# A change to a kernel

A Trainium2 kernel in Tile for eight cores. Each change is traced through the code before it is run; then its result is given, and at the end why.

## The inputs

From the reference program:

~~~python
kernel_name = 'mk_cond_resid_d1_seqx_r2_e96b3f'
_drawn_inputs = setup_float32
def setup_float32(seed: int=0):
    np.random.seed(seed)
    _w = jnp.asarray
    def _rec_inputs():
        import jax
        import jax.numpy as jnp
        _rk = jax.random.key(0)
        x = -0.0003929 + 0.9999 * jax.random.normal(jax.random.fold_in(_rk, 1), (128, 128, 512), jnp.float32)
        _lenS = 128 - jax.random.randint(jax.random.fold_in(_rk, 7), (128,), 0, max(1, 128 // 4) + 1, jnp.int32)
        _lenS2 = 128 - jax.random.randint(jax.random.fold_in(_rk, 8), (128,), 0, max(1, 128 // 4) + 1, jnp.int32)
        cond_2048 = 0.00782532 + 1.00527 * jax.random.normal(jax.random.fold_in(_rk, 11), (128, 1024), jnp.float32)
        return (x, cond_2048)
    x, cond_2048 = _rec_inputs()
    def _L0_cond_setup():
        import jax, jax.numpy as jnp
        import numpy as np
        B, S, D_MODEL, D_INNER, D_STATE = (4, 2048, 512, 1024, 16)
        key = jax.random.key(0)
        ks = jax.random.split(key, 12)
        inp = {'x': jax.random.normal(ks[0], (B, S, D_MODEL), jnp.float32), 't_emb': jax.random.normal(ks[1], (B, D_INNER), jnp.float32), 'W_in': jax.random.normal(ks[2], (2 * D_INNER, D_MODEL), jnp.float32) * 0.02, 'W_conv': jax.random.normal(ks[3], (D_INNER, 1, 4), jnp.float32) * 0.1, 'b_conv': jnp.zeros((D_INNER,), jnp.float32), 'ln_g': jnp.ones((D_INNER,), jnp.float32), 'ln_b': jnp.zeros((D_INNER,), jnp.float32), 'W_xproj': jax.random.normal(ks[4], (3 * D_STATE, D_INNER), jnp.float32) * 0.02, 'W_dt': jax.random.normal(ks[5], (D_STATE, D_STATE), jnp.float32) * 0.01, 'b_dt': jax.random.uniform(ks[6], (D_STATE,), jnp.float32) * 0.1, 'A_log': jax.random.normal(ks[7], (D_STATE,), jnp.float32) * 0.1, 'D': jnp.ones((D_INNER,), jnp.float32) * 0.1, 'W_out': jax.random.normal(ks[8], (D_MODEL, D_INNER), jnp.float32) * 0.02}
        return inp
    _L0_cond_all = _L0_cond_setup()
    _L0_cond_in = {k: v for k, v in _L0_cond_all.items() if k in ('W_in', 'W_conv', 'b_conv', 'ln_g', 'ln_b', 'W_xproj', 'W_dt', 'b_dt', 'A_log', 'D', 'W_out')}
    del _L0_cond_all
    return {'x': x, 'cond_2048': cond_2048, 'L0_cond_W_in': _L0_cond_in['W_in'], 'L0_cond_W_conv': _L0_cond_in['W_conv'], 'L0_cond_b_conv': _L0_cond_in['b_conv'], 'L0_cond_ln_g': _L0_cond_in['ln_g'], 'L0_cond_ln_b': _L0_cond_in['ln_b'], 'L0_cond_W_xproj': _L0_cond_in['W_xproj'], 'L0_cond_W_dt': _L0_cond_in['W_dt'], 'L0_cond_b_dt': _L0_cond_in['b_dt'], 'L0_cond_A_log': _L0_cond_in['A_log'], 'L0_cond_D': _L0_cond_in['D'], 'L0_cond_W_out': _L0_cond_in['W_out']}
def setup_float32(seed=0):
    import zlib
    import numpy as np
    out = dict(_drawn_inputs(seed))
    spreads = {'L0_cond_b_conv': (0.0, 0.1),
     'L0_cond_ln_g': (1.0, 0.2),
     'L0_cond_ln_b': (0.0, 0.1),
     'L0_cond_D': (0.10000000149011612, 0.6)}
    factors = {'L0_cond_W_dt': 34.564, 'L0_cond_b_dt': 27.367, 'L0_cond_A_log': 8.0}
    for name, (base, spread) in spreads.items():
        noise = np.random.default_rng([zlib.crc32(name.encode()), seed]).standard_normal(out[name].shape)
        drawn = base * np.exp(spread * noise) if base else spread * noise
        out[name] = jnp.asarray(drawn.astype(out[name].dtype))
    for name, factor in factors.items():
        out[name] = (out[name] * factor).astype(out[name].dtype)
    return out
def setup_inputs():
    return {k: jnp.asarray(v).astype(jnp.bfloat16) for k, v in setup_float32(0).items()}
~~~

## The kernel

This version passes the check below.

~~~python
from contextlib import ExitStack
import ml_dtypes
import numpy as np
import concourse.bass as bass
from concourse import mybir
from concourse.dve_ops import TENSOR_ADD_SAT
F32 = mybir.dt.float32
F16 = mybir.dt.float16
BF16 = mybir.dt.bfloat16
ACT = mybir.ActivationFunctionType
ALU = mybir.AluOpType
NB = 16
S = 128
DM = 512
DI = 1024
TB = 16
NK = S // TB
PREFIX = "L0_cond_"
def input_shard_spec():
    eight = ("core_a", "core_b", "hbm")
    return {"x": (eight, None, None), "cond_2048": (eight, None)}
def _constants():
    p = np.arange(128)
    j, tq, b = p // 32, (p // 8) % 4, p % 8
    t = tq * 4 + j
    dp = np.zeros((128, 4, 128), np.float16)
    for s in range(4):
        dp[(p + 32 * s) % 128, s, p] = 1
    pi = np.zeros((128, 128), np.float32)
    pi[p, t * 8 + b] = 1
    m48 = np.zeros((128, 48), np.float32)
    m48[:32, :32] = np.eye(32)
    rep = np.zeros((128, 128), np.float32)
    rep[p[:16], :] = (np.arange(128)[None, :] % 16 == np.arange(16)[:, None])
    first = [("idb", np.eye(128)), ("piT", pi.T)]
    half = [
        ("dp", dp.reshape(128, 512)),
        ("mtok", b[:, None] == np.arange(8)),
        ("rt", t[:, None] == np.arange(16)),
        ("mbd", (p // 16)[:, None] == np.arange(8)),
        ("mt4", tq[:, None] == np.arange(4)),
    ]
    brain = [
        ("pi", pi),
        ("m48", m48),
        ("rep", rep),
    ]
    return first, half, brain
def kernel(tc, ins, outs):
    nc = tc.nc
    ctx = ExitStack()
    with ctx:
        _body(ctx, tc, nc, ins, outs)
def _body(ctx, tc, nc, ins, outs):
    x, cond = ins["x"], ins["cond_2048"]
    W = {k[len(PREFIX):]: v for k, v in ins.items() if k.startswith(PREFIX)}
    out = outs[0]
    cst = ctx.enter_context(tc.sbuf_pool(name="cst", bufs=1))
    wrk = ctx.enter_context(tc.sbuf_pool(name="wrk", bufs=2))
    hp = ctx.enter_context(tc.sbuf_pool(name="hp", bufs=36))
    pu = ctx.enter_context(tc.psum_pool(name="pu", bufs=3))
    pb = ctx.enter_context(tc.psum_pool(name="pb", bufs=2))
    C = {}
    parts3 = _constants()
    def load_const(i, nm, dt, npdt, eng):
        arr = np.concatenate([np.asarray(v, np.float32) for _, v in parts3[i]], axis=1).astype(npdt)
        t_ = cst.tile(list(arr.shape), dt, name="k_" + nm)
        eng.dma_start(out=t_[:], in_=nc.inline_tensor(arr, name="c_" + nm)[:])
        o = 0
        for n, v in parts3[i]:
            C[n] = t_[:, o:o + v.shape[1]]
            o += v.shape[1]
    early = [True]
    flip = [0]
    def bank(dtype=F32):
        n = 512 if dtype == F32 else 1024
        if early[0]:
            flip[0] += 1
            if flip[0] % 5 > 1:
                return pu.tile([128, 2 * n], dtype, name="u", tag="u")[:, 0:n]
        return pb.tile([128, n], dtype, name="bank", tag="bank")[:, :]
    WT = []
    def fetch_win(r):
        wt = hp.tile([128, 2, DM], BF16, name="wt", tag="h")
        nc.sync.dma_start(out=wt[:], in_=W["W_in"][r * 128:(r + 2) * 128, :].rearrange("(a p) d -> p a d", p=128))
        WT.append((r, wt))
    ones = cst.tile([128, 128], F16, name="ones")
    nc.vector.memset(ones[:], 1.0)
    gb = cst.tile([128, DI], BF16, name="gb")
    nc.vector.memset(gb[:], 0.0)
    half = cst.tile([128, 2], F32, name="half")
    nc.vector.memset(half[:], 0.5)
    warm = cst.tile([128, 2], F32, name="warm")
    load_const(0, "ci", BF16, ml_dtypes.bfloat16, nc.sync)
    idb = C["idb"]
    wcr = cst.tile([8, 512], BF16, name="wcr")
    nc.scalar.dma_start(out=wcr[:], in_=W["W_conv"][:, :, :].rearrange("(o p) a q -> o (p a q)", p=128))
    load_const(1, "ch", F16, np.float16, nc.gpsimd)
    dp = C["dp"].rearrange("p (s n) -> p s n", s=4)
    fetch_win(0)
    xs = [wrk.tile([128, 2, DM], BF16, name="x", tag="x", bufs=4)]
    xq = x[:, :, :].rearrange("(g b) t d -> b t g d", g=2)
    for b, eng in enumerate((nc.scalar, nc.gpsimd, nc.sync, nc.scalar, nc.gpsimd, nc.sync, nc.scalar, nc.gpsimd)):
        eng.dma_start(out=xs[0][b::8, :, :], in_=xq[b, 0:TB])
    fetch_win(2)
    cnd = hp.tile([16, DI], BF16, name="cnd", tag="h")
    nc.gpsimd.dma_start(out=cnd[:], in_=cond[:, :])
    vrow = cst.tile([24, 128], BF16, name="vrow")
    for i, n in enumerate(("ln_g", "ln_b", "b_conv")):
        nc.scalar.dma_start(out=vrow[8 * i:8 * i + 8, :], in_=W[n][:].rearrange("(o p) -> o p", p=128))
    nc.scalar.activation(warm[:], half[:], ACT.Silu)
    fetch_win(4)
    fetch_win(6)
    load_const(2, "cb", BF16, ml_dtypes.bfloat16, nc.sync)
    wx = hp.tile([48, DI], BF16, name="wx", tag="h")
    nc.sync.dma_start(out=wx[:], in_=W["W_xproj"][:, :])
    nc.sync.dma_start(out=C["m48"][32:48, 32:48], in_=W["W_dt"][:, :].rearrange("a b -> b a"), allow_slow_non_contiguous=True)
    small = cst.tile([16, 2], BF16, name="small")
    nc.sync.dma_start(out=small[:, 0:1], in_=W["b_dt"][:].unsqueeze(1), allow_slow_non_contiguous=True)
    nc.sync.dma_start(out=small[:, 1:2], in_=W["A_log"][:].unsqueeze(1), allow_slow_non_contiguous=True)
    nc.gpsimd.dma_start(out=gb[16:17, :], in_=W["ln_g"][:].unsqueeze(0))
    nc.gpsimd.dma_start(out=gb[17:18, :], in_=W["ln_b"][:].unsqueeze(0))
    winT = cst.tile([128, 4, 2 * DI], BF16, name="winT")
    woutT = cst.tile([128, 8, DM], BF16, name="woutT")
    dbc = cst.tile([128, DI], BF16, name="dbc")
    nc.gpsimd.dma_start(out=dbc[:], in_=W["D"][:].partition_broadcast(128))
    xdr = [nc.dram_tensor(f"xrel{k}", [2, 128, DM], BF16) for k in range(NK)]
    def relay_x(k):
        if k < NK:
            for g in range(2):
                nc.sync.dma_start(out=xdr[k][g].rearrange("(t b) d -> b t d", b=8), in_=x[g * 8:g * 8 + 8, k * TB:(k + 1) * TB, :])
    def load_x(k):
        t_ = wrk.tile([128, 2, DM], BF16, name="x", tag="x", bufs=4)
        nc.sync.dma_start(out=t_[:], in_=xdr[k][:, :, :].rearrange("g p d -> p g d"))
        xs.append(t_)
    relay_x(1)
    wp = cst.tile([128, 8, 49], F16, name="wp")
    nc.vector.memset(wp[:], 1.0)
    zero16 = cst.tile([128, 16], F32, name="zero16")
    nc.vector.memset(zero16[:], 0.0)
    xr = cst.tile([128, 8, 2, 19, 8], F16, name="xr")
    nc.gpsimd.memset(xr[:, :, :, 0:3, :].rearrange("p c g t b -> p (c g) (t b)"), 0.0)
    NW = 2
    WYs, MSs = [], []
    for i in range(NW):
        ms = cst.tile([128, 2, 128], F16, name=f"ms{i}")
        nc.gpsimd.memset(ms[:], 0.0)
        MSs.append(ms)
        wy = cst.tile([128, 2, 16, 32], F16, name=f"wy{i}")
        nc.gpsimd.memset(wy[:], 0.0)
        WYs.append(wy)
    hzero = hp.tile([128, DI], F16, name="h", tag="h")
    nc.gpsimd.memset(hzero[:], 0.0)
    cvec = cst.tile([128, 56], F32, name="cvec")
    lng, lnb, bcv = cvec[:, 0:8], cvec[:, 8:16], cvec[:, 16:24]
    teT = cst.tile([128, 8, 2, 8], F32, name="teT")
    diagw = cst.tile([128, 8, 4, 128], F16, name="diagw")
    dg = cst.tile([128, 8, 128], F16, name="dg")
    mt4 = cst.tile([128, 4], F32, name="mt4")
    wraw = cst.tile([128, 8, 48], F16, name="wraw")
    srow = cst.tile([128, 2, 48], F32, name="srow")
    bda = cst.tile([128, 2], F32, name="bda")
    bB = hp.tile([128, 8, 128], F16, name="bB", tag="h")
    def turn_win():
        r, wt = WT.pop(0)
        pt = bank(BF16)
        for a in range(2):
            for kd in range(4):
                nc.tensor.transpose(pt[:, (kd * 2 + a) * 128:(kd * 2 + a + 1) * 128], wt[:, a, kd * 128:(kd + 1) * 128], idb)
        if early[0] and r % 4:
            nc.vector.tensor_copy(out=winT[:, :, r * 128:(r + 2) * 128], in_=pt.rearrange("p (k c) -> p k c", k=4))
        else:
            nc.scalar.copy(out=winT[:, :, r * 128:(r + 2) * 128], in_=pt.rearrange("p (k c) -> p k c", k=4))
    def warm_up():
        ps = bank()
        for _ in range(9):
            nc.tensor.matmul(ps, lhsT=ones[:], rhs=gb[:, 0:512], start=True, stop=True)
    def taps():
        pt = bank(BF16)
        for q in range(4):
            nc.tensor.transpose(pt[:, 8 * q:8 * q + 8], wcr[:].rearrange("o (p q) -> o q p", q=4)[:, q, :], idb[0:8, 0:8])
        nc.vector.tensor_copy(out=cvec[:, 24:56], in_=pt[:, 0:32])
    def diagonals(c):
        for q in range(4):
            nc.vector.tensor_scalar(out=diagw[:, c, q, :], in0=dp[:, 0, :], scalar1=cvec[:, 24 + q * 8 + c:25 + q * 8 + c], scalar2=None, op0=ALU.mult)
    def embedding():
        pt = bank(BF16)
        for c in range(8):
            nc.tensor.transpose(pt[:, 16 * c:16 * c + 16], cnd[:, c * 128:(c + 1) * 128], idb[0:16, 0:16])
        nc.vector.tensor_copy(out=teT[:].rearrange("p c g b -> p (c g b)"), in_=pt[:, 0:128])
    def vectors():
        pt = bank(BF16)
        nc.tensor.transpose(pt[:, 0:24], vrow[:], idb[0:24, 0:24])
        nc.vector.tensor_copy(out=cvec[:, 0:24], in_=pt[:, 0:24])
        nc.vector.tensor_copy(out=mt4[:], in_=C["mt4"])
        nc.gpsimd.tensor_copy(out=bB[:], in_=lnb.unsqueeze(2).to_broadcast([128, 8, 128]))
        for c in range(8):
            nc.gpsimd.tensor_tensor(out=dg[:, c, :], in0=dp[:, 0, :], in1=lng[:, c:c + 1].to_broadcast([128, 128]), op=ALU.mult)
    def project_weights():
        wps = bank()
        for c in range(8):
            nc.tensor.matmul(wps[:, c * 48:(c + 1) * 48], lhsT=wx[:, c * 128:(c + 1) * 128], rhs=C["m48"][0:48, :], start=True, stop=True)
        nc.vector.tensor_copy(out=wraw[:], in_=wps[:, 0:384].rearrange("p (c m) -> p c m", c=8))
        nc.vector.tensor_tensor(out=wp[:, :, 0:48], in0=wraw[:], in1=lng.unsqueeze(2).to_broadcast([128, 8, 48]), op=ALU.mult)
    def more_weights():
        srp = bank()
        for c in range(8):
            nc.tensor.matmul(srp[:, 0:48], lhsT=ones[:], rhs=wp[:, c, 0:48], start=(c == 0), stop=(c == 7))
        for c in range(8):
            nc.tensor.matmul(srp[:, 64:112], lhsT=bB[:, c, :], rhs=wraw[:, c, :], start=(c == 0), stop=(c == 7))
        nc.vector.tensor_copy(out=srow[:], in_=srp[:, 0:128].rearrange("p (a m) -> p a m", a=2)[:, :, 0:48])
        bap = bank()
        nc.tensor.matmul(bap[:, 0:2], lhsT=C["rep"][0:16, :], rhs=small[:], start=True, stop=True)
        nc.vector.tensor_copy(out=bda[:, 0:1], in_=bap[:, 0:1])
        nc.scalar.activation(bda[:, 1:2], bap[:, 1:2], ACT.Tanh)
        nc.vector.tensor_scalar(out=bda[:, 1:2], in0=bda[:, 1:2], scalar1=-0.01, scalar2=None, op0=ALU.mult)
    def late_weights():
        for r in range(8, 16, 2):
            fetch_win(r)
        wts = []
        for r in range(4):
            wt = hp.tile([128, DI], BF16, name="wt", tag="h")
            nc.sync.dma_start(out=wt[:], in_=W["W_out"][r * 128:(r + 1) * 128, :])
            wts.append(wt)
        for _ in range(4):
            turn_win()
            yield 0.6, 0.95, 0
        for r in range(4):
            pt = bank(BF16)
            for c in range(8):
                nc.tensor.transpose(pt[:, c * 128:(c + 1) * 128], wts[r][:, c * 128:(c + 1) * 128], idb)
            nc.scalar.copy(out=woutT[:, :, r * 128:(r + 1) * 128], in_=pt.rearrange("p (c m) -> p c m", c=8))
            yield 0.6, 0.95, 0
    ST = {}
    def front(k):
        st = ST[k] = {}
        if k:
            load_x(k)
            relay_x(k + 1)
        if k == 0:
            warm_up()
            turn_win()
            taps()
        pt = bank(BF16)
        for kd in range(4):
            for g in range(2):
                nc.tensor.transpose(pt[:, (kd * 2 + g) * 128:(kd * 2 + g + 1) * 128], xs[k][:, g, kd * 128:(kd + 1) * 128], C["piT"])
        xT = st["xT"] = wrk.tile([128, 4, 2, 128], BF16, name="xT", tag="xT", bufs=4)
        if k == 0:
            nc.vector.tensor_copy(out=xT[:].rearrange("p a b c -> p (a b c)"), in_=pt)
        else:
            nc.scalar.copy(out=xT[:].rearrange("p a b c -> p (a b c)"), in_=pt)
        if k == 0:
            diagonals(0)
            diagonals(1)
            embedding()
        if k:
            nc.gpsimd.tensor_copy(out=xr[:, :, :, 0:3, :].rearrange("p c g t b -> p (c g) (t b)"),
                                  in_=xr[:, :, :, 16:19, :].rearrange("p c g t b -> p (c g) (t b)"))
        yield 0.6, 0.95, 1.3
        xc = st["xc"] = wrk.tile([128, 8, 2, 224], F16, name="xc", tag="xc", bufs=2)
        def conv(cp):
            ps = bank()
            for a in range(2):
                c = cp * 2 + a
                for g in range(2):
                    for q in range(4):
                        nc.tensor.matmul(ps[:, a * 256 + g * 128:a * 256 + (g + 1) * 128], lhsT=diagw[:, c, q, :],
                                         rhs=xr[:, c, g, q:q + 16, :].rearrange("p (u j) b -> p j u b", j=4), start=(q == 0), stop=(q == 3))
            for a in range(2):
                c = cp * 2 + a
                nc.scalar.activation(xc[:, c, :, 96:224], ps[:, a * 256:(a + 1) * 256].rearrange("p (g n) -> p g n", g=2), ACT.Silu, bias=bcv[:, c:c + 1])
            for a in range(2):
                c = cp * 2 + a
                nc.gpsimd.tensor_copy(out=xc[:, c, :, 0:96], in_=xc[:, c, :, 128:224])
        for cp in range(4):
            if k == 0:
                if cp < 3:
                    turn_win()
                if cp == 1:
                    vectors()
            ps = bank()
            for a in range(2):
                c = cp * 2 + a
                o = ps[:, a * 256:(a + 1) * 256]
                for kd in range(4):
                    for g in range(2):
                        nc.tensor.matmul(o[:, g * 128:(g + 1) * 128], lhsT=winT[:, kd, c * 128:(c + 1) * 128], rhs=xT[:, kd, g, :].rearrange("p (j u b) -> p u j b", u=4, j=4), start=(kd == 0 and g == 0 and a == 0), stop=(kd == 3), skip_group_check=True)
                if a == 0:
                    yield -0.65, 0, 0
            dst = xr[:, cp * 2:cp * 2 + 2, :, 3:19, :].rearrange("p c g t b -> p (c g) t b")
            src = ps.rearrange("p (e t b) -> p e t b", e=4, t=16)
            emb = teT[:, cp * 2:cp * 2 + 2].rearrange("p c g b -> p (c g) b").unsqueeze(2).to_broadcast([128, 4, 16, 8])
            if early[0]:
                nc.vector.tensor_tensor(out=dst, in0=src, in1=emb, op=ALU.add)
                if k == 0 and cp < 3:
                    diagonals(2 * cp + 2)
                    diagonals(2 * cp + 3)
            else:
                nc.scalar.copy(out=dst, in_=src)
                nc.gpsimd.tensor_tensor(out=dst, in0=dst, in1=emb, op=ALU.add)
            yield 0.65, 0.5, 0.3
            if cp:
                conv(cp - 1)
                yield 1.15, 0.75, 0.3
        if k == 0:
            project_weights()
            more_weights()
        conv(3)
        yield 1.15, 0.75, 1.2
        ps = bank()
        psv = ps.rearrange("p (g n) -> p g n", g=2)
        for g in range(2):
            for c in range(8):
                nat = xc[:, c, g, 96:224]
                nc.tensor.matmul(psv[:, g, 0:128], lhsT=nat, rhs=nat, start=(c == 0 and g == 0), stop=(c == 7), skip_group_check=True)
                nc.tensor.matmul(psv[:, g, 128:177], lhsT=nat, rhs=wp[:, c, :], start=False, stop=(c == 7), skip_group_check=True)
        pr = st["pr"] = wrk.tile([128, 2, 177], F32, name="pr", tag="pr", bufs=1)
        nc.scalar.copy(out=pr[:], in_=psv[:, :, 0:177])
        yield 1.9, 0.35, 0
    def back(k):
        st = ST[k]
        xc, pr = st["xc"], st["pr"]
        e2 = wrk.tile([128, 2], F32, name="e2", tag="e2")
        for g in range(2):
            junk = wrk.tile([128, 128], F32, name="junk", tag="junk", bufs=1)
            nc.vector.tensor_tensor_reduce(out=junk[:], in0=pr[:, g, 0:128], in1=dp[:, 0, :], scale=1.0, scalar=0.0, op0=ALU.mult, op1=ALU.add, accum_out=e2[:, g:g + 1])
        sv = wrk.tile([128, 4, 2], F32, name="sv", tag="sv")
        ms = MSs[k % NW]
        nc.vector.tensor_scalar(out=sv[:, 0, :], in0=pr[:, :, 176], scalar1=-1.0 / DI, scalar2=None, op0=ALU.mult)
        nc.vector.tensor_tensor(out=sv[:, 3, :], in0=sv[:, 0, :], in1=sv[:, 0, :], op=ALU.mult)
        nc.vector.scalar_tensor_tensor(out=sv[:, 3, :], in0=e2[:], scalar=1.0 / DI, in1=sv[:, 3, :], op0=ALU.mult, op1=ALU.subtract)
        nc.vector.tensor_scalar(out=sv[:, 3, :], in0=sv[:, 3, :], scalar1=0.0, scalar2=1e-5, op0=ALU.max, op1=ALU.add)
        nc.gpsimd.tensor_tensor(out=sv[:, 1, :], in0=sv[:, 3, :], in1=half[:], op=ALU.pow)
        wide = [128, 2, 48]
        fast = early[0]
        ve = nc.vector if fast else nc.gpsimd
        q = wrk.tile(wide, F32, name="q", tag="q")
        q2 = wrk.tile(wide, F32, name="q2", tag="q2")
        ve.tensor_tensor(out=q[:], in0=srow[:, 0, :].unsqueeze(1).to_broadcast(wide), in1=sv[:, 0, :].unsqueeze(2).to_broadcast(wide), op=ALU.mult)
        ve.tensor_tensor(out=q[:], in0=q[:], in1=pr[:, :, 128:176], op=ALU.add)
        yield 0, 0, 0
        nc.vector.reciprocal(out=sv[:, 2, :], in_=sv[:, 1, :])
        nc.vector.tensor_copy(out=ms[:, :, 16:19], in_=sv[:, 0:3, :].rearrange("p a g -> p g a"))
        ve.tensor_tensor(out=q2[:], in0=srow[:, 1, :].unsqueeze(1).to_broadcast(wide), in1=sv[:, 1, :].unsqueeze(2).to_broadcast(wide), op=ALU.mult)
        ve.tensor_tensor(out=q[:], in0=q[:], in1=q2[:], op=ALU.add)
        ve.tensor_tensor(out=q[:], in0=q[:], in1=sv[:, 2, :].unsqueeze(2).to_broadcast(wide), op=ALU.mult)
        yield 0, 0, 0
        pm = bank()
        for gh in range(4):
            nc.tensor.matmul(pm[:, gh * 128:(gh + 1) * 128], lhsT=ms[:, gh // 2, :], rhs=dp[:, (4 - gh) % 4, :], start=True, stop=True)
        msT = wrk.tile([128, 512], F16, name="msT", tag="msT", bufs=1)
        nc.scalar.copy(out=msT[:], in_=pm)
        pr2 = bank()
        for gh in range(4):
            nc.tensor.matmul(pr2[:, gh:gh + 1], lhsT=dp[:, (4 - gh) % 4, :], rhs=ms[:, gh // 2, 18:19], start=True, stop=True)
        rs = wrk.tile([128, 4], F32, name="rs", tag="rs")
        nc.scalar.copy(out=rs[:], in_=pr2[:, 0:4])
        yield 0.5, 0.6, 0
        xn = st["xn"] = [wrk.tile([128, 2, 512], F16, name=f"xn{g}", tag=f"xn{g}", bufs=2) for g in range(2)]
        n2 = wrk.tile([128, 4], F32, name="n2", tag="n2")
        for gh in range(4):
            g, h = gh // 2, gh % 2
            ps = bank()
            for c4 in range(4):
                c = h * 4 + c4
                nc.tensor.matmul(ps[:, c4 * 128:(c4 + 1) * 128], lhsT=xc[:, c, g, (3 - gh) * 32:(3 - gh) * 32 + 128], rhs=dg[:, c, :], start=(c4 == 0), stop=False, skip_group_check=True)
            nc.tensor.matmul(ps, lhsT=msT[:, gh * 128:(gh + 1) * 128], rhs=gb[:, h * 512:(h + 1) * 512], start=False, stop=True, skip_group_check=True)
            nc.scalar.activation(xn[g][:, h, :], ps, ACT.Copy, scale=rs[:, gh:gh + 1])
            if gh == 1:
                yield 1.1, 1.15, 0
        for gh in range(4):
            g, h = gh // 2, gh % 2
            jk = wrk.tile([128, 512], BF16, name="jk", tag="jk", bufs=1)
            if fast:
                nc.vector.tensor_tensor_reduce(out=jk[:], in0=xn[g][:, h, :], in1=xn[g][:, h, :], scale=1.0, scalar=0.0, op0=ALU.mult, op1=ALU.add, accum_out=n2[:, gh:gh + 1])
            else:
                nc.scalar.activation(jk[:], xn[g][:, h, :], ACT.Square, accum_out=n2[:, gh:gh + 1])
            if gh == 1:
                yield 1.1, 1.75, 0
        n2b = wrk.tile([128, 4], BF16, name="n2b", tag="n2b")
        nc.scalar.copy(out=n2b[:], in_=n2[:])
        yield 0, 0, 0
        pn = bank()
        for gh in range(4):
            nc.tensor.matmul(pn[:, gh // 2:gh // 2 + 1], lhsT=dp[:, gh, :], rhs=n2b[:, gh:gh + 1], start=(gh % 2 == 0), stop=(gh % 2 == 1))
        sB = wrk.tile([128, 2], F32, name="sB", tag="sB")
        nc.scalar.copy(out=sB[:], in_=pn[:, 0:2])
        nc.gpsimd.tensor_tensor(out=sB[:], in0=sB[:], in1=half[:], op=ALU.pow)
        yield 0.15, 0.1, 0
        nc.vector.tensor_scalar(out=sB[:], in0=sB[:], scalar1=1.0, scalar2=None, op0=ALU.min)
        ve.tensor_tensor(out=q[:, :, 0:16], in0=q[:, :, 0:16], in1=sB[:].unsqueeze(2).to_broadcast([128, 2, 16]), op=ALU.mult)
        L = wrk.tile([128, 2, 3, 128], F16, name="L", tag="L", bufs=1)
        for g in range(2):
            ve.tensor_tensor(out=L[:, g, :, :].rearrange("p s (b d) -> p s b d", b=8),
                                    in0=q[:, g, :].rearrange("p (s d) -> p s d", s=3).unsqueeze(2).to_broadcast([128, 3, 8, 16]),
                                    in1=C["mtok"].unsqueeze(1).unsqueeze(3).to_broadcast([128, 3, 8, 16]), op=ALU.mult)
        yield 0, 0, 0
        yield 0, 0, 0
        sc = bank()
        scp = sc[:, 0:96].rearrange("p (g s t) -> p g s t", g=2, s=3)
        for g in range(2):
            for s_ in range(3):
                nc.tensor.matmul(scp[:, g, s_, :], lhsT=L[:, g, s_, :], rhs=C["rt"], start=True, stop=True)
        av = wrk.tile([128, 2, 16], F32, name="av", tag="av")
        nc.scalar.activation(av[:], scp[:, :, 2, :], ACT.Tanh, bias=bda[:, 0:1])
        scv = wrk.tile([128, 2, 2, 16], F32, name="scv", tag="scv")
        nc.scalar.copy(out=scv[:], in_=scp[:, :, 0:2, :])
        yield 0.2, 0.3, 0
        nc.vector.tensor_scalar(out=av[:], in0=av[:], scalar1=bda[:, 1:2], scalar2=1.0, op0=ALU.mult, op1=ALU.add)
        P = st["P"] = wrk.tile([128, 2, 16], F32, name="P", tag="P")
        for g in range(2):
            init = 1.0 if k == 0 else ST[k - 1]["P"][:, g, 15:16]
            nc.vector.tensor_tensor_scan(out=P[:, g, :], data0=av[:, g, :], data1=zero16[:], initial=init, op0=ALU.mult, op1=ALU.add)
        rP = wrk.tile([128, 2, 16], F32, name="rP", tag="rP")
        nc.vector.reciprocal(out=rP[:], in_=P[:])
        BT = wrk.tile([128, 2, 16], F32, name="BT", tag="BT")
        ve.tensor_tensor(out=BT[:], in0=scv[:, :, 0, :], in1=rP[:], op=ALU.mult)
        Lt = wrk.tile([128, 2, 224], F16, name="Lt", tag="Lt", bufs=1)
        for g in range(2):
            for lo, n, j0 in ((96, 4, 0), (0, 3, 1)):
                ve.tensor_tensor(out=Lt[:, g, lo:lo + 32 * n].rearrange("p (j u b) -> p j u b", j=n, u=4),
                                        in0=BT[:, g, :].rearrange("p (u j) -> p j u", j=4)[:, j0:j0 + n, :].unsqueeze(3).to_broadcast([128, n, 4, 8]),
                                        in1=C["mbd"].unsqueeze(1).unsqueeze(1).to_broadcast([128, n, 4, 8]), op=ALU.mult)
        hl = st["hl"] = wrk.tile([128, 2, 2, 16], F32, name="hl", tag="hl")
        ve.tensor_scalar(out=hl[:, 0], in0=rP[:], scalar1=10.0, scalar2=1.0, op0=ALU.mult, op1=ALU.mult)
        ve.tensor_scalar(out=hl[:, 1], in0=rP[:], scalar1=-10.0, scalar2=1.0, op0=ALU.mult, op1=ALU.mult)
        yield 0, 0, 0
        yield 0, 0, 0
        pw = bank()
        for gh in range(4):
            nc.tensor.matmul(pw[:, gh * 128:(gh + 1) * 128], lhsT=Lt[:, gh // 2, (3 - gh) * 32:(3 - gh) * 32 + 128], rhs=dp[:, 0, :], start=True, stop=True)
        WU = st["WU"] = wrk.tile([128, 4, 4, 128], F16, name="WU", tag="WU")
        for u in range(4):
            if fast and u % 2:
                nc.vector.tensor_scalar(out=WU[:, :, u, :], in0=pw.rearrange("p (a n) -> p a n", a=4), scalar1=mt4[:, u:u + 1], scalar2=None, op0=ALU.mult)
            else:
                nc.scalar.activation(WU[:, :, u, :], pw.rearrange("p (a n) -> p a n", a=4), ACT.Copy, scale=mt4[:, u:u + 1])
        CP = wrk.tile([128, 2, 16], F32, name="CP", tag="CP")
        ve.tensor_tensor(out=CP[:], in0=scv[:, :, 1, :], in1=P[:], op=ALU.mult)
        WY = st["WY"] = WYs[k % NW]
        for g in range(2):
            for u in range(4):
                nc.gpsimd.tensor_tensor(out=WY[:, g, u * 4:u * 4 + 4, u * 8:u * 8 + 8],
                                        in0=CP[:, g, u * 4:u * 4 + 4].unsqueeze(2).to_broadcast([128, 4, 8]),
                                        in1=C["mbd"].unsqueeze(1).to_broadcast([128, 4, 8]), op=ALU.mult)
        yield 0.5, 1.9, 0
    def inject(k, t, g):
        st = ST[k]
        u_ = pu.tile([128, DI], F32, name="u", tag="u")
        for h in range(2):
            gh = g * 2 + h
            r = 32 * ((t + gh) % 4)
            nc.tensor.matmul(u_[:, h * 512:(h + 1) * 512], lhsT=st["WU"][r:r + 32, gh, t // 4, :], rhs=st["xn"][g][r:r + 32, h, :], start=True, stop=True)
        return u_
    def burst(k, t):
        return [inject(k, t, g) for g in range(2)]
    def scan(k, t, g, u_):
        st = ST[k]
        hs = st.setdefault("h", {})
        prev = hzero if (k == 0 and t == 0) else (hs[t - 1, g] if t else ST[k - 1]["h"][TB - 1, g])
        hn = hs[t, g] = hp.tile([128, DI], F16, name="h", tag="h")
        nc.vector.custom_op(TENSOR_ADD_SAT, out=hn[:], in0=prev[:], in1=u_[:], s0=st["hl"][:, 0, g, t:t + 1], s1=st["hl"][:, 1, g, t:t + 1])
    def scan_step(k, t, us):
        for g in range(2):
            scan(k, t, g, us[g])
    def make_xd(k, g, h):
        xd = ST[k].setdefault("xd", {})
        if h == 0:
            xd[g] = wrk.tile([128, 2, 512], F16, name=f"xd{g}", tag=f"xd{g}", bufs=1)
        nc.gpsimd.tensor_tensor(out=xd[g][:, h, :], in0=ST[k]["xn"][g][:, h, :], in1=dbc[:, h * 512:(h + 1) * 512], op=ALU.mult)
    evs = [nc.dram_tensor(f"ev{i}", [8, 128, 2 * DM], BF16) for i in range(NK - 1)]
    ov = out[:, :, :].rearrange("(r g b) (k t) d -> k r g t b d", r=8, g=2, k=NK)
    ovb = out[:, :, :].rearrange("(r g b) (k t) d -> k g b t r d", r=8, g=2, k=NK)
    def y_rows(ps, k, g, h, us, first):
        st = ST[k]
        if first:
            nc.tensor.matmul(ps, lhsT=dp[:, g * 2 + h, :], rhs=st["xd"][g][:, h, :], start=True, stop=False, skip_group_check=True)
        for u in us:
            for j in range(4):
                t = u * 4 + j
                nc.tensor.matmul(ps[32 * j:32 * j + 32, :], lhsT=st["WY"][:, g, t, :], rhs=st["h"][t, g][:, h * 512:(h + 1) * 512], start=False, stop=(u == 3), skip_group_check=True)
    def phase_y(k):
        st = ST[k]
        st["yb"] = []
        for g in range(2):
            for h in range(2):
                ps = bank()
                y_rows(ps, k, g, h, (0, 1), True)
                yield -1.1, 0, 0
                y_rows(ps, k, g, h, (2, 3), False)
                yb = wrk.tile([128, 512], BF16, name="yb", tag="yb", bufs=5)
                nc.scalar.copy(out=yb[:], in_=ps)
                st["yb"].append(yb)
                yield 0.7, 0.5, 0
    def gates(k, mult):
        st = ST[k]
        st["sg"] = []
        for g in range(2):
            sg = wrk.tile([128, 2, 512], BF16, name="sg", tag="sg")
            st["sg"].append(sg)
            for h in range(2):
                ps = bank()
                for kd in range(4):
                    nc.tensor.matmul(ps, lhsT=st["xT"][:, kd, g, :], rhs=winT[:, kd, DI + h * 512:DI + (h + 1) * 512], start=(kd == 0), stop=(kd == 3))
                nc.scalar.activation(sg[:, h, :], ps, ACT.Silu)
                if mult:
                    yb = st["yb"][g * 2 + h]
                    nc.gpsimd.tensor_tensor(out=yb[:], in0=yb[:], in1=sg[:, h, :], op=ALU.mult)
                yield 1.0, 0.5, (1.3 if g and h else 0)
    def turn_z(k, g):
        st = ST[k]
        pt = bank(BF16)
        for c in range(8):
            nc.tensor.transpose(pt[:, c * 128:(c + 1) * 128], st["yb"][g * 2 + c // 4][:, (c % 4) * 128:(c % 4 + 1) * 128], C["pi"])
        zT = wrk.tile([128, 8, 128], BF16, name="zT", tag="zT")
        st.setdefault("zT", {})[g] = zT
        return pt, zT[:].rearrange("p a b -> p (a b)")
    def project(k, g, ps, cs, residual):
        if residual:
            nc.tensor.matmul(ps, lhsT=idb, rhs=xs[k][:, g, :], start=True, stop=False)
        for c in cs:
            nc.tensor.matmul(ps, lhsT=ST[k]["zT"][g][:, c, :], rhs=woutT[:, c, :], start=(c == 0 and not residual), stop=(c == 7))
    def phase3(k):
        st = ST[k]
        yield from gates(k, True)
        for g in range(2):
            pt, zf = turn_z(k, g)
            nc.scalar.copy(out=zf, in_=pt)
            yield 0.6, 0.95, 1.2
        st["ot"] = wrk.tile([128, 2, DM], BF16, name="ot", tag="ot")
        for g in range(2):
            ps = bank()
            project(k, g, ps, range(4), False)
            yield -1.05, 0, 0
            project(k, g, ps, range(4, 8), False)
            of = wrk.tile([128, DM], F32, name="of", tag="of", bufs=1)
            nc.scalar.copy(out=of[:], in_=ps)
            nc.gpsimd.tensor_tensor(out=st["ot"][:, g, :], in0=of[:], in1=xs[k][:, g, :], op=ALU.add)
            yield 1.05, 0.5, 0
    def gather(k):
        ot, ev = ST[k]["ot"], evs[k]
        with tc.collective(replica_groups=[list(range(8))], shared_outs=[ev[:, :, :]], sems=1) as cc:
            (recv,) = cc.sems
            cc.remote_dma_broadcast_einops(ev[:, :, :], ot[:].rearrange("p g d -> p (g d)"), remote_sem=recv, repeat="R p f -> S R p f", strict_dest=False)
            cc.wait_inc(recv, 16, acquire=[ev[:, :, :]])
        for r in range(8):
            for g in range(2):
                nc.sync.dma_start(out=ov[k, r, g], in_=ev[r, :, g * DM:(g + 1) * DM].rearrange("(t b) d -> t b d", b=8))
        yield 0, 0, 0
    every = winT[:].rearrange("p a b -> p (a b)").rearrange("p (g r d) -> p g r d", g=2, r=8)
    def pause(c):
        yield c, 0, 0
    def drain(*gens):
        gens = list(gens)
        while gens:
            for g_ in list(gens):
                if next(g_, None) is None:
                    gens.remove(g_)
    def chain(*gens):
        for g_ in gens:
            yield from g_
    class Clock:
        def __init__(self):
            self.pe = self.act = self.dve = self.half = 0.0
            self.banks = [0.0, 0.0]
            self.is_open = False
        def run(self, piece, ready=0.0):
            pe, act, _ = piece
            if abs(pe) > 0:
                if not self.is_open:
                    self.pe = max(self.pe, self.banks[0])
                self.pe = max(self.pe, ready) + abs(pe)
                self.is_open = pe < 0
            if act:
                self.act = max(self.act, self.pe + 0.15) + act
            if pe > 0:
                self.banks = [self.banks[1], max(self.act, self.pe) + 0.15]
        def inject(self):
            self.pe = max(self.pe, self.half + 0.1) + 0.4
            return self.pe
        def scan(self, ready, extra):
            self.half = max(self.dve, ready + 0.2) + 1.26
            self.dve = self.half + 1.26 + extra
    class Streams:
        def __init__(self, clock, *gens):
            self.clock = clock
            self.gens = [[g_, cost, head, head, 0.0] for g_, cost, head in gens]
            self.open = None
        def __bool__(self):
            return bool(self.gens)
        def step(self):
            e = self.open or min(self.gens, key=lambda e_: (max(e_[4] - self.clock.pe, 0.0), e_[2]))
            piece = next(e[0], None)
            if piece is None:
                self.gens.remove(e)
                self.open = None
                return 0.0
            self.clock.run(piece, e[4])
            pe, _, lag = piece
            self.open = e if pe < 0 else None
            e[2] += (1.0 - e[3]) * abs(pe) / max(e[1], 1e-3)
            e[4] = self.clock.pe + lag
            return abs(pe)
    E = mybir.EngineType
    with tc.manual_schedule(engines={E.PE, E.DVE, E.Pool, E.Activation}):
        drain(front(0))
        chain_ = back(0)
        f1 = front(1)
        fill = {0: 1, 2: 1, 4: 1, 6: 1, 7: 1, 9: 1, 10: 2}
        n = 0
        while next(chain_, None) is not None:
            for _ in range(fill.get(n, 0)):
                next(f1, None)
            n += 1
        early[0] = False
        clock = Clock()
        us = burst(0, 0)
        ready = clock.inject()
        for k in range(NK - 1):
            side = back(k + 1)
            a_cost, b_cost = (5.0 if k == 0 else 18.0), 12.2
            a_gen = late_weights() if k == 0 else chain(phase_y(k - 1), phase3(k - 1))
            if k:
                a_gen = chain(a_gen, pause(2.0), gather(k - 1))
                a_cost += 2.0
            if k + 2 < NK:
                b_gen = front(k + 2)
            else:
                b_gen, b_cost = iter(()), 0.0
            streams = Streams(clock, (a_gen, a_cost, 0.0), (b_gen, b_cost, 0.0))
            pre = f1 if k == 0 else iter(())
            total = a_cost + b_cost + 4.2
            spent, first = 0.0, 0
            for t in range(TB):
                scan_step(k, t, us)
                clock.scan(ready, 0.15)
                if t + 1 < TB:
                    us = burst(k, t + 1)
                    ready = clock.inject()
                pre_spent = 0.0
                while pre_spent < 1.6 or clock.is_open:
                    piece = next(pre, None)
                    if piece is None:
                        break
                    clock.run(piece)
                    pre_spent += abs(piece[0])
                if not pre_spent:
                    while streams.open:
                        spent += streams.step()
                    piece = next(side, None)
                    if piece:
                        clock.run(piece)
                        spent += piece[0]
                    while streams and spent < (t + 1 - first) * total / (TB - first):
                        spent += streams.step()
                else:
                    first = t + 1
                if t in (8, 9, 12, 13):
                    i = (8, 9, 12, 13).index(t)
                    make_xd(k, i // 2, i % 2)
            drain(side)
            while streams:
                streams.step()
            us = burst(k + 1, 0)
            ready = clock.inject()
        k = NK - 1
        st = ST[k]
        st["yb"], st["ot"] = {}, wrk.tile([128, 2, DM], BF16, name="ot", tag="ot")
        half_t = TB // 2
        seq = [(t, g) for t in range(half_t) for g in range(2)] + [(t, g) for g in range(2) for t in range(half_t, TB)]
        queue = {seq[0]: us[0], seq[1]: us[1]}
        main = chain(phase_y(k - 1), phase3(k - 1), pause(0.5), gather(k - 1), gates(k, False))
        ys = {}
        cc_stack = ExitStack()
        def multiply(g, h):
            yb = wrk.tile([128, 512], BF16, name="yb", tag="yb", bufs=5)
            nc.vector.tensor_tensor(out=yb[:], in0=ys[g, h], in1=st["sg"][g][:, h, :], op=ALU.mult)
            st["yb"][g * 2 + h] = yb
        def finish_z(g):
            pt, zf = turn_z(k, g)
            nc.scalar.copy(out=zf[:, 0:512], in_=pt[:, 0:512])
            if g:
                nc.vector.tensor_copy(out=zf[:, 512:1024], in_=pt[:, 512:1024])
            else:
                nc.scalar.copy(out=zf[:, 512:1024], in_=pt[:, 512:1024])
        def finish_o(g):
            ps = bank()
            project(k, g, ps, range(8), True)
            nc.scalar.copy(out=st["ot"][:, g, :], in_=ps)
            cc.remote_dma_broadcast_einops(every[:, g], st["ot"][:, g, :], remote_sem=cc.sems[g], repeat="R p f -> S p R f")
        def store(g):
            cc.wait_inc(cc.sems[g], 16, acquire=[every[:, g]])
            for b in range(8):
                (nc.scalar if g and b % 2 else nc.sync).dma_start(out=ovb[k, g, b], in_=every[b::8, g])
        for i, (t, g) in enumerate(seq):
            scan(k, t, g, queue.pop((t, g)))
            if i + 2 < len(seq):
                queue[seq[i + 2]] = inject(k, *seq[i + 2])
            spent = 0.0
            while spent < 1.25 or clock.is_open:
                piece = next(main, None)
                if piece is None:
                    break
                clock.run(piece)
                spent += abs(piece[0])
            if i in (16, 17, 19, 20):
                j = (16, 17, 19, 20).index(i)
                make_xd(k, j // 2, j % 2)
            if i == 22:
                drain(main)
                cc = cc_stack.enter_context(tc.collective(replica_groups=[list(range(8))], shared_outs=[every], sems=2))
            if i in (23, 24):
                h = i - 23
                ys[0, h] = bank()
                y_rows(ys[0, h], k, 0, h, range(4), True)
            if i in (24, 25):
                multiply(0, i - 24)
            if i == 26:
                finish_z(0)
            if i == 28:
                finish_o(0)
            if i == 29:
                acc = pu.tile([128, DI], F32, name="u", tag="u")
                for h in range(2):
                    ys[1, h] = acc[:, h * 512:(h + 1) * 512]
                    y_rows(ys[1, h], k, 1, h, range(3), True)
        for h in range(2):
            y_rows(ys[1, h], k, 1, h, (3,), False)
        for h in range(2):
            multiply(1, h)
        finish_z(1)
        finish_o(1)
        store(0)
        store(1)
        cc_stack.close()
~~~

## The check

Each version is built for the chip and then run in the instruction-level simulator with its race detector on. The run must end, and the outputs must be finite and agree with the reference within bounds. A version can fail by a data race, a semaphore race, a deadlock, NaN or inf, wrong values, a read of memory that it has not written, or a refusal by the build. The simulator fills memory that was never written with NaN and refuses most reads of bytes that still belong to an earlier tile. Tile gives a tile its slot at its first write; tiles of one tag take their slots in the order in which the code first writes them, while other ready work may be reordered; a deadlock over slots is found when the kernel is built.

## Change 1, to the kernel above

~~~diff
--- before.py
+++ after.py
@@ -57,7 +57,7 @@
     out = outs[0]
     cst = ctx.enter_context(tc.sbuf_pool(name="cst", bufs=1))
     wrk = ctx.enter_context(tc.sbuf_pool(name="wrk", bufs=2))
-    hp = ctx.enter_context(tc.sbuf_pool(name="hp", bufs=36))
+    hp = ctx.enter_context(tc.sbuf_pool(name="hp", bufs=18))
     pu = ctx.enter_context(tc.psum_pool(name="pu", bufs=3))
     pb = ctx.enter_context(tc.psum_pool(name="pb", bufs=2))
     C = {}
@@ -81,10 +81,10 @@
         return pb.tile([128, n], dtype, name="bank", tag="bank")[:, :]
     WT = []
     def fetch_win(r):
-        wt = hp.tile([128, 2, DM], BF16, name="wt", tag="h")
+        wt = hp.tile([128, 2, DM], BF16, name="wt", tag="h0", bufs=18)
         nc.sync.dma_start(out=wt[:], in_=W["W_in"][r * 128:(r + 2) * 128, :].rearrange("(a p) d -> p a d", p=128))
         WT.append((r, wt))
-    ones = cst.tile([128, 128], F16, name="ones")
+    ones = hp.tile([128, 128], F16, name="ones", tag="h1", bufs=20)
     nc.vector.memset(ones[:], 1.0)
     gb = cst.tile([128, DI], BF16, name="gb")
     nc.vector.memset(gb[:], 0.0)
@@ -93,7 +93,7 @@
     warm = cst.tile([128, 2], F32, name="warm")
     load_const(0, "ci", BF16, ml_dtypes.bfloat16, nc.sync)
     idb = C["idb"]
-    wcr = cst.tile([8, 512], BF16, name="wcr")
+    wcr = hp.tile([8, 512], BF16, name="wcr", tag="h1", bufs=20)
     nc.scalar.dma_start(out=wcr[:], in_=W["W_conv"][:, :, :].rearrange("(o p) a q -> o (p a q)", p=128))
     load_const(1, "ch", F16, np.float16, nc.gpsimd)
     dp = C["dp"].rearrange("p (s n) -> p s n", s=4)
@@ -103,16 +103,16 @@
     for b, eng in enumerate((nc.scalar, nc.gpsimd, nc.sync, nc.scalar, nc.gpsimd, nc.sync, nc.scalar, nc.gpsimd)):
         eng.dma_start(out=xs[0][b::8, :, :], in_=xq[b, 0:TB])
     fetch_win(2)
-    cnd = hp.tile([16, DI], BF16, name="cnd", tag="h")
+    cnd = hp.tile([16, DI], BF16, name="cnd", tag="h1", bufs=20)
     nc.gpsimd.dma_start(out=cnd[:], in_=cond[:, :])
-    vrow = cst.tile([24, 128], BF16, name="vrow")
+    vrow = hp.tile([24, 128], BF16, name="vrow", tag="h1", bufs=20)
     for i, n in enumerate(("ln_g", "ln_b", "b_conv")):
         nc.scalar.dma_start(out=vrow[8 * i:8 * i + 8, :], in_=W[n][:].rearrange("(o p) -> o p", p=128))
     nc.scalar.activation(warm[:], half[:], ACT.Silu)
     fetch_win(4)
     fetch_win(6)
     load_const(2, "cb", BF16, ml_dtypes.bfloat16, nc.sync)
-    wx = hp.tile([48, DI], BF16, name="wx", tag="h")
+    wx = hp.tile([48, DI], BF16, name="wx", tag="h1", bufs=20)
     nc.sync.dma_start(out=wx[:], in_=W["W_xproj"][:, :])
     nc.sync.dma_start(out=C["m48"][32:48, 32:48], in_=W["W_dt"][:, :].rearrange("a b -> b a"), allow_slow_non_contiguous=True)
     small = cst.tile([16, 2], BF16, name="small")
@@ -149,7 +149,7 @@
         wy = cst.tile([128, 2, 16, 32], F16, name=f"wy{i}")
         nc.gpsimd.memset(wy[:], 0.0)
         WYs.append(wy)
-    hzero = hp.tile([128, DI], F16, name="h", tag="h")
+    hzero = hp.tile([128, DI], F16, name="h", tag="h1", bufs=20)
     nc.gpsimd.memset(hzero[:], 0.0)
     cvec = cst.tile([128, 56], F32, name="cvec")
     lng, lnb, bcv = cvec[:, 0:8], cvec[:, 8:16], cvec[:, 16:24]
@@ -160,7 +160,7 @@
     wraw = cst.tile([128, 8, 48], F16, name="wraw")
     srow = cst.tile([128, 2, 48], F32, name="srow")
     bda = cst.tile([128, 2], F32, name="bda")
-    bB = hp.tile([128, 8, 128], F16, name="bB", tag="h")
+    bB = hp.tile([128, 8, 128], F16, name="bB", tag="h1", bufs=20)
     def turn_win():
         r, wt = WT.pop(0)
         pt = bank(BF16)
@@ -174,7 +174,7 @@
     def warm_up():
         ps = bank()
         for _ in range(9):
-            nc.tensor.matmul(ps, lhsT=ones[:], rhs=gb[:, 0:512], start=True, stop=True)
+            nc.tensor.matmul(ps, lhsT=ones[:], rhs=ones[:].unsqueeze(1).to_broadcast([128, 4, 128]), start=True, stop=True)
     def taps():
         pt = bank(BF16)
         for q in range(4):
@@ -219,7 +219,7 @@
             fetch_win(r)
         wts = []
         for r in range(4):
-            wt = hp.tile([128, DI], BF16, name="wt", tag="h")
+            wt = hp.tile([128, DI], BF16, name="wt", tag="h0", bufs=18)
             nc.sync.dma_start(out=wt[:], in_=W["W_out"][r * 128:(r + 1) * 128, :])
             wts.append(wt)
         for _ in range(4):
@@ -323,8 +323,8 @@
         xc, pr = st["xc"], st["pr"]
         e2 = wrk.tile([128, 2], F32, name="e2", tag="e2")
         for g in range(2):
-            junk = wrk.tile([128, 128], F32, name="junk", tag="junk", bufs=1)
-            nc.vector.tensor_tensor_reduce(out=junk[:], in0=pr[:, g, 0:128], in1=dp[:, 0, :], scale=1.0, scalar=0.0, op0=ALU.mult, op1=ALU.add, accum_out=e2[:, g:g + 1])
+            junk = wrk.tile([128, 512], BF16, name="jk", tag="jk", bufs=1)
+            nc.vector.tensor_tensor_reduce(out=junk[:, 0:128], in0=pr[:, g, 0:128], in1=dp[:, 0, :], scale=1.0, scalar=0.0, op0=ALU.mult, op1=ALU.add, accum_out=e2[:, g:g + 1])
         sv = wrk.tile([128, 4, 2], F32, name="sv", tag="sv")
         ms = MSs[k % NW]
         nc.vector.tensor_scalar(out=sv[:, 0, :], in0=pr[:, :, 176], scalar1=-1.0 / DI, scalar2=None, op0=ALU.mult)
@@ -372,7 +372,7 @@
         for gh in range(4):
             g, h = gh // 2, gh % 2
             jk = wrk.tile([128, 512], BF16, name="jk", tag="jk", bufs=1)
-            if fast:
+            if fast and h:
                 nc.vector.tensor_tensor_reduce(out=jk[:], in0=xn[g][:, h, :], in1=xn[g][:, h, :], scale=1.0, scalar=0.0, op0=ALU.mult, op1=ALU.add, accum_out=n2[:, gh:gh + 1])
             else:
                 nc.scalar.activation(jk[:], xn[g][:, h, :], ACT.Square, accum_out=n2[:, gh:gh + 1])
@@ -432,12 +432,9 @@
             nc.tensor.matmul(pw[:, gh * 128:(gh + 1) * 128], lhsT=Lt[:, gh // 2, (3 - gh) * 32:(3 - gh) * 32 + 128], rhs=dp[:, 0, :], start=True, stop=True)
         WU = st["WU"] = wrk.tile([128, 4, 4, 128], F16, name="WU", tag="WU")
         for u in range(4):
-            if fast and u % 2:
-                nc.vector.tensor_scalar(out=WU[:, :, u, :], in0=pw.rearrange("p (a n) -> p a n", a=4), scalar1=mt4[:, u:u + 1], scalar2=None, op0=ALU.mult)
-            else:
-                nc.scalar.activation(WU[:, :, u, :], pw.rearrange("p (a n) -> p a n", a=4), ACT.Copy, scale=mt4[:, u:u + 1])
+            nc.scalar.activation(WU[:, :, u, :], pw.rearrange("p (a n) -> p a n", a=4), ACT.Copy, scale=mt4[:, u:u + 1])
         CP = wrk.tile([128, 2, 16], F32, name="CP", tag="CP")
-        ve.tensor_tensor(out=CP[:], in0=scv[:, :, 1, :], in1=P[:], op=ALU.mult)
+        nc.gpsimd.tensor_tensor(out=CP[:], in0=scv[:, :, 1, :], in1=P[:], op=ALU.mult)
         WY = st["WY"] = WYs[k % NW]
         for g in range(2):
             for u in range(4):
@@ -459,7 +456,7 @@
         st = ST[k]
         hs = st.setdefault("h", {})
         prev = hzero if (k == 0 and t == 0) else (hs[t - 1, g] if t else ST[k - 1]["h"][TB - 1, g])
-        hn = hs[t, g] = hp.tile([128, DI], F16, name="h", tag="h")
+        hn = hs[t, g] = hp.tile([128, DI], F16, name=f"h{g}", tag=f"h{g}", bufs=(18, 20)[g])
         nc.vector.custom_op(TENSOR_ADD_SAT, out=hn[:], in0=prev[:], in1=u_[:], s0=st["hl"][:, 0, g, t:t + 1], s1=st["hl"][:, 1, g, t:t + 1])
     def scan_step(k, t, us):
         for g in range(2):
@@ -607,7 +604,7 @@
         drain(front(0))
         chain_ = back(0)
         f1 = front(1)
-        fill = {0: 1, 2: 1, 4: 1, 6: 1, 7: 1, 9: 1, 10: 2}
+        fill = {0: 1, 2: 1, 4: 1, 6: 1, 7: 1, 9: 1, 10: 1}
         n = 0
         while next(chain_, None) is not None:
             for _ in range(fill.get(n, 0)):
@@ -628,7 +625,7 @@
                 b_gen = front(k + 2)
             else:
                 b_gen, b_cost = iter(()), 0.0
-            streams = Streams(clock, (a_gen, a_cost, 0.0), (b_gen, b_cost, 0.0))
+            streams = Streams(clock, (a_gen, a_cost, 0.0), (b_gen, b_cost, 0.35 if k else 0.0))
             pre = f1 if k == 0 else iter(())
             total = a_cost + b_cost + 4.2
             spent, first = 0.0, 0
~~~

### Trace

1. The hunks, in order.
- `hp` default `bufs` goes from 36 to 18. The single tag `h` becomes `h0` (18 slots) and `h1` (20 slots).
- `fetch_win` tiles and the `W_out` `wt` tiles move to `h0`.
- `ones`, `wcr` and `vrow` leave `cst` for `h1`. `cnd`, `wx`, `hzero` and `bB` go from `h` to `h1`.
- `warm_up` streams a broadcast of `ones` in place of `gb`.
- `junk` shares tag `jk` as BF16.
- `if fast and h` moves two first-chunk squares to ScalarE.
- `WU` is written by ScalarE alone, and `CP` moves to GpSimd.
- Scan tiles take tag `h{g}`.
- `fill[10]` goes from 2 to 1.
- The second stream gets head 0.35 when `k` is nonzero.

2. Is there space? An `hp` slot is 2048 bytes, the largest tile of either tag.
- Before: `cst` 55428, `hp` 36 × 2048 = 73728, `wrk` 81080, in all 210236.
- The change adds two slots (4096) and drops `ones` 256, `wcr` 1024, `vrow` 256 and `junk` 512, giving 212284.
- Rounding small tiles up to 32 bytes adds 156 in `cst` and 232 in `wrk`, giving 212672.
- The Trainium skill's SBUF page gives 224 − 16 = 208 KiB per partition, which is 212992. The sum fits, with little to spare.

3. Are the new operands legal? The `warm_up` operand `ones[:].unsqueeze(1).to_broadcast([128, 4, 128])` has 512 columns with a step of 0, and `ones` is written by `nc.vector.memset(ones[:], 1.0)`. The result is never read. `CP` on GpSimd reads `scv` and `P`, both SBUF F32, so no PSUM operand reaches GpSimd. `WU` on ScalarE reads `pw` in PSUM, as the even `u` already did.

4. Does BF16 `junk` damage `e2`? The accumulator output is F32. Each row keeps one nonzero product, the diagonal one. Even if rounded to BF16 first, that is a relative error of at most about 0.2% in the second moment. This is small.

5. Do the early `h1` tiles fit? `ones`, `wcr`, `cnd`, `vrow`, `wx`, `hzero` and `bB` are seven of 20. All have their last reader in `front(0)` or at the first scans. No pressure there.

6. `h0` in chunk 0: the four `fetch_win` tiles are turned in `front(0)`. `late_weights` later claims eight more. If it starts near t = 4, five scan tiles and eight weight tiles make 13 of 18, and t = 10 is the first scan needing a weight tile released. The turns run roughly every other step by then, and six releases are needed by t = 15. This looks sufficient; the estimate is coarse.

7. What must be released in steady state? During chunk k, all 16 tiles per g of chunk k−1 stay live until `y_rows` reads them: `rhs=st["h"][t, g][:, h * 512:(h + 1) * 512]`, for h = 0 and then h = 1. So `h0` has 2 free slots and `h1` has 4. `scan(2, 0)` needs the g=0, h=1, u=(0, 1) block on TensorE. `scan(4, 1)` needs the g=1, h=1, u=(0, 1) block. Under `manual_schedule`, TensorE and VectorE run in written order.

8. A middle trip, k = 1 to 5. `total` = 20 + 12.2 + 4.2 = 36.4, or 2.275 per step. Head 0.35 keeps stream a first until 7.0 of its 20 is spent.
- t=0: 1.1, 1.8, 2.9. g0h1's first half is issued.
- t=1: the open piece gives 3.6, then 4.7.
- t=2: the open piece gives 5.4, side adds 0.5 for 5.9, then 7.0. g1h1's first half is issued.

Both blocks precede the scans that need them, so these chunks do not stall for ever.

9. The last trip of that loop, k = 6. Here `k + 2 < NK` is false, so `b_gen, b_cost = iter(()), 0.0`. `total` = 20 + 0 + 4.2 = 24.2, or 1.5125 per step. The side pieces of `back(7)` count 0, 0, 0.5, 1.1, 1.1, 0 for t = 0 to 5.
- t=0, limit 1.5125: 1.1, then 1.8. g0h0 done.
- t=1, limit 3.025: 2.9, then 3.6. g0h1 done, so `scan(2, 0)` is served.
- t=2, limit 4.5375: side gives 4.1, then 5.2, with g1h0's first half left open.
- t=3, limit 6.05: the open piece gives 5.9, side gives 7.0, and no further step runs.
- t=4, limit 7.5625: side gives 8.1, and no step runs.
- t=5, limit 9.075: side adds 0, then g1h1's first half brings 9.2.

So the block that frees `h1` is written at t = 5, after `burst(6, 6)`.

10. Can TensorE reach it? `scan(6, 4, 1)` wants a 21st `h1` tile: 16 from chunk 5 plus t = 0 to 3 of chunk 6 fill all 20. It waits for g1h1. On TensorE, t = 4 writes `burst(6, 5)`, and t = 5 writes `burst(6, 6)` ahead of g1h1. The `u` tiles come from `pu`, three slots, and with `early[0]` False nothing else uses them.
- (5,0) takes the slot freed by `scan(3, 1)`.
- (5,1) takes the slot freed by `scan(4, 0)`, which needs only `h0` and goes through.
- (6,0) needs the slot of (4,1), which is released only by `scan(4, 1)`.

The three live `u` tiles are (4,1), (5,0) and (5,1). Their readers are at or behind the stalled scan on VectorE. TensorE therefore stops at inject (6,0), before g1h1, while `scan(4, 1)` waits for g1h1. That is a closed cycle.

11. Could any `h1` slot come free otherwise? Every chunk-5 g=1 tile is read by g1h1: t 0–7 in its first half, t 8–15 in its second. Chunk 6 tiles are read only by `phase_y(6)`, later still. `hzero`, `bB` and the other early tiles were released long before and are already counted as free slots. Nothing else returns a slot.

12. Did the old pool avoid this? One tag with 36 slots had 4 free, and the g=0 blocks written at t = 0 and 1 gave back 16 more for either g. That is 20 tiles, enough through t = 9, while g1h1 comes at t = 5. After the split, tiles freed in `h0` cannot serve `h1`, which accounts for the difference.

13. Weighing. Space is tight but sums under the limit, operands are legal, and precision effects are small. The `h1` cycle in chunk 6 follows from fixed engine orders and fixed counts, so it holds on every schedule. A cycle over slots is found at the build, before any value is computed. The forecast is a deadlock.

Verdict before the run: it deadlocks (chance of passing: 6 in 100).

### Result

The version deadlocked.

~~~text
concourse.bass_interp.DeadlockException: Deadlock detected!
Tile h1_5099 (needed by I-5100, InstCustomDveAnt from kernel.py::460) is waiting for a slot of tag 'h1' (without tag= or offset=, a tile's tag is its name) of pool 'hp' (bufs=20); all of that tag's slots are held by h1_4260, h1_4315, h1_4350, h1_4394, h1_4445, h1_4481, h1_4524, h1_4569, h1_4612, h1_4665, h1_4714, h1_4766, h1_4788, h1_4841, h1_4873, h1_4938, h1_4948, h1_4993, h1_5028, h1_5062.
Tile u_5129 (needed by I-5130, InstMatmult from kernel.py::451) is waiting for a slot of tag 'u' (without tag= or offset=, a tile's tag is its name) of pool 'pu' (bufs=3); all of that tag's slots are held by u_5067, u_5101, u_5104.
If the tiles on a line above must be live at the same time, raise bufs= for their tag or give some of them another tag.
Core 0, ins I-5126, InstCustomDveAnt from kernel.py::460 deadlocked waiting for instruction I-5100, InstCustomDveAnt from kernel.py::460 to start in instruction I-5126
Core 0, ins I-5128, InstCustomDveAnt from kernel.py::460 deadlocked waiting for instruction I-5100, InstCustomDveAnt from kernel.py::460 to complete in instruction I-5128
Core 0, ins I-5131, InstMatmult from kernel.py::451 deadlocked waiting for instruction I-5130, InstMatmult from kernel.py::451 to start in instruction I-5131
Core 0, ins I-5133, InstMatmult from kernel.py::451 deadlocked waiting for instruction I-5131, InstMatmult from kernel.py::451 to start in instruction I-5133
Core 0, ins I-5142, InstMatmult from kernel.py::475 deadlocked waiting for instruction I-5134, InstMatmult from kernel.py::451 to start in instruction I-5142
Core 0, ins I-5143, InstMatmult from kernel.py::479 deadlocked waiting for instruction I-5142, 
~~~

## Trying a fix

Steps 9 and 10 found it: `h1_5099`, needed by I-5100, is the 21st tile against `bufs=20`; `u_5129` waits behind `u_5067`, `u_5101` and `u_5104`. The message is cut after I-5143. The repair tried here writes g1h1 earlier; the zero `b_cost` caused its lateness.

~~~diff
--- before.py
+++ after.py
@@ -625,5 +625,5 @@
                 b_gen = front(k + 2)
             else:
-                b_gen, b_cost = iter(()), 0.0
+                b_gen = iter(())
             streams = Streams(clock, (a_gen, a_cost, 0.0), (b_gen, b_cost, 0.35 if k else 0.0))
             pre = f1 if k == 0 else iter(())
~~~

At k = 6 the allowance becomes 2.275 per step, so g0h1 starts at t=0 and g1h1 at t=2, ahead of `scan(4, 1)`. The empty stream just drops out. The tail reaches g1h1 at i=3, before its `scan(4, 1)` at i=9. No memory is added. The gather of chunk 5 moves earlier, and a race or value fault hidden by the deadlock could still show, but both look unlikely. Chance of passing: 88 in 100.

The patched version passed the check.

The pass confirms that writing g1h1 earlier cures the cycle, which is found at the build; the patched version was not run on a chip. It adds no waits or slots. It gives up the even spread of chunk 5's work over k = 6, which now ends several steps sooner, `gather(5)` included. The limit in `while streams and spent <` is another place to mend. The single run does not prove any hunk of the change alone.

## Why change 1 failed

The rule comes from the code and the message: a slot of a tag returns only after its tile's last access, here its last reader, and slots of `h0` cannot serve `h1`. The reader that frees an `h1` slot must therefore be written ahead of any TensorE work that waits on the stalled scan.

In the passing kernel one 36-slot tag protected these lines: g=0 tiles, whose last reading block is first issued at t = 1, gave their slots to either g.

On a chip. The build stops while the instructions are being ordered, so no program exists and nothing reaches a chip.

The trace in hindsight. The cause is right; steps 9 and 10 decided it. Recounting gives the same step sums and 212672 bytes.

Step 10 is false in "nothing else uses them": `acc = pu.tile([128, DI], F32, name="u", tag="u")` takes a `u` slot in the last chunk, too late to matter.

Step 11 is false in "read only by `phase_y(6)`": the next `scan` also reads each tile as `prev`, which frees nothing sooner.

Step 6 guessed "near t = 4"; the count gives t = 3, and t = 10 still needs the first released slot. Step 7 took written order on the engines without support; I-5142 waiting on I-5134 agrees.

In the patched version `b_cost` stays 12.2 at k = 6, so the sums reach 2.9, 4.7 and 7.0 at t = 0, 1 and 2. The empty stream is removed when it is first picked and issues nothing.

To carry over. When one slot pool is split into tags, count live tiles per tag for every trip. Include the last trip, where a stream is empty and its pacing limit shrinks, and check that the releasing reads are written ahead of the matmuls that need the stalled scan.
